# A change to a kernel

A Trainium2 kernel in raw Bass. Each change is traced through the code before it is run; then its result is given, and at the end why.

## The inputs

From the reference program:

~~~python
kernel_name = 'mk_flamingo_gated_d2_seqx_r8_68eb39'
~~~

The reference program's inputs, by name, type and shape:

~~~text
x: float32 [16, 256, 128]
ctx_1024: float32 [16, 1601, 128]
mask_BxS2_bf1: bool [16, 1601]
mask_Bx1xSxS2_ik1: int32 [16, 1, 256, 1601]
g_xattn: float32 [2]
g_ffn: float32 [2]
L0_xattn_Wq: float32 [128, 128]
L0_xattn_bq: float32 [128]
L0_xattn_Wk: float32 [128, 128]
L0_xattn_bk: float32 [128]
L0_xattn_Wv: float32 [128, 128]
L0_xattn_bv: float32 [128]
L0_xattn_Wo: float32 [128, 128]
L0_xattn_bo: float32 [128]
L0_ffn_W_fc: float32 [512, 128]
L0_ffn_ln_w: float32 [512]
L0_ffn_ln_b: float32 [512]
L0_ffn_W_proj: float32 [128, 512]
L1_xattn_Wq: float32 [128, 128]
L1_xattn_Wk: float32 [128, 128]
L1_xattn_Wv: float32 [128, 128]
L1_xattn_Wo: float32 [128, 128]
L1_xattn_bo: float32 [128]
L1_ffn_router_w: float32 [128, 8]
L1_ffn_w1: float32 [8, 128, 256]
L1_ffn_w3: float32 [8, 128, 256]
L1_ffn_w2: float32 [8, 256, 128]
~~~

## The kernel

This version passes the check below. Parts that the changes do not touch are left out, as marked.

~~~python
from contextlib import ExitStack
import concourse.bass as bass
from concourse import mybir
from concourse.alu_op_type import AluOpType as ALU
B, S, D = 16, 256, 128
S2 = 1601
H, DH = 16, 8
P = 128
QT = S // P
KT = -(-S2 // P)
S2P = KT * P
NT = B * QT
FF = 512
NE, FE = 8, 256
HP = H // 2
K_PARTS = (0, 1, 0, 1, 2, 0)
Q_PARTS = (0, 0, 1, 1, 0, 2)
NPROD = len(K_PARTS)
ROWS_OF_HEADS = 2 * DH
MAX_ROW = NPROD * ROWS_OF_HEADS
BIAS_ROW = MAX_ROW + 6
SCALE = float(DH) ** -0.5
LN_EPS = 1e-5
GAMMA_EPS = 1e-6
MASKED = -(2.0 ** 100)
PADDED = -(2.0 ** 120)
F32 = mybir.dt.float32
BF16 = mybir.dt.bfloat16
I32 = mybir.dt.int32
U8 = mybir.dt.uint8
ACT = mybir.ActivationFunctionType
AX = mybir.AxisListType
# ... lines 33 to 63 stand in the diff
        if x_in is not None:
            dve.wait_ge(x_in, 16)
        for t in range(NT):
            nc.vector.bn_stats(bn[:, t, :], x[:, QT + t, :])
        dve.drain()
        for t in range(NT):
            nc.vector.bn_aggr(mv[:, t, :], bn[:, t, :])
        dve.drain()
        nc.vector.tensor_scalar(ve[:], mv[:, :, 1], LN_EPS, None, ALU.add).then_inc(ve_ready, 1)
        dve.wait_ge(rstd_ready, 1)
    def on_gpsimd(pool):
# ... lines 75 to 79 left out
def attention(nc, layer, x, stats, ident, ident_bf, head_of, row_of, d, scratch):
    first = layer == 0
    with ExitStack() as ctx:
        def sb(name, shape, dt):
            return ctx.enter_context(nc.sbuf_tensor(f"a{layer}_{name}", shape, dt))
        def pb(name, shape, dt=F32):
            return ctx.enter_context(nc.psum_tensor(f"a{layer}_{name}", shape, dt))
        def sem(name):
            return ctx.enter_context(nc.semaphore(f"a{layer}_{name}"))
        bn, mv, ve, rstd, minus_half = stats
        kx = sb("kx", [P, 2, HP, S2P], BF16)
        qx = sb("qx", [P, 2, HP, 2, S], BF16)
        vx = sb("vx", [P, 2, KT, H, DH + 1], F32)
        ctxT = sb("ctxT", [P, 2, S2], F32)
        kf = sb("kf", [P, S2], F32)
        kr = sb("kr", [P, S2], F32)
        kparts = sb("kparts", [P, 3, S2], BF16)
        qf = sb("qf", [P, 2, S], F32)
        qr = sb("qr", [P, 2, S], F32)
        qparts = sb("qparts", [P, 3, 2, S], BF16)
        probs = sb("probs", [P, NPB, 2 * S], F32)
        outT = sb("outT", [P, GROUPS, S], F32)
        attn = sb("attn", [P, QT, D], F32)
        attnT = sb("attnT", [P, S], F32)
        rsum = sb("rsum", [P, QT, H], F32)
# ... lines 105 to 111 stand in the diff
        wq = sb("wq", [P, D], F32)
        wk = sb("wk", [P, D], F32)
        wv = sb("wv", [P, D], F32)
        wo = sb("wo", [P, D], F32)
        bo = sb("bo", [P, D], F32)
        gate = sb("gate", [P, 1], F32)
        tgate = sb("tgate", [P, 1], F32)
        bk = sb("bk", [P, 1], F32)
        bq = sb("bq", [P, 1], F32)
        bq2 = sb("bq2", [P, 2], F32)
        if first:
            bv = sb("bv", [P, D], F32)
            keep = sb("keep", [P, S2], BF16)
            all_keep = sb("all_keep", [B, S2], U8)
            ones_kept = sb("ones_kept", [B, S2], BF16)
            bias = sb("bias", [B + 1, S2P], BF16)
        else:
# ... lines 129 to 138 stand in the diff
        x_in = sem("x_in")
        zeroed = sem("zeroed")
        zeros_kept = sem("zeros_kept")
        bias_ready = sem("bias_ready")
        ready = sem("ready")
        ve_ready, rstd_ready = sem("ve_ready"), sem("rstd_ready")
# ... lines 145 to 150 stand in the diff
        shared_dve = sem("shared_dve")
        shared_read = sem("shared_read")
        group_copied = sem("group_copied")
        half_done = sem("half_done")
        parts_in = [sem("parts_in0"), sem("parts_in1")]
        ctx_in = [sem("ctx_in0"), sem("ctx_in1")]
        mask_landed = sem("mask_landed")
        mbias_ready = sem("mbias_ready")
        mbias_free = sem("mbias_free")
        kf_ready = sem("kf_ready")
        km_ready = sem("km_ready")
        khi_ready = sem("khi_ready")
        kr_ready = sem("kr_ready")
        kmid_ready = sem("kmid_ready")
# ... lines 165 to 176 left out
        with nc.Block() as block:
            stats_dve, stats_pool = layer_norm_stats(nc, block, x, bn, mv, ve, rstd, minus_half,
                                                     ve_ready, rstd_ready, x_in if first else None)
            @block.sync
            def _(sp):
                n = 0
                if first:
                    sp.dma_start(x[:, QT:, :], d["x"].rearrange("b (t p) c -> p (b t) c", p=P)).then_inc(x_in, 16)
# ... lines 185 to 194 left out
                sp.wait_ge(zeroed, 1)
                for par in range(2):
                    sp.dma_start(qscr[par, 3].rearrange("p c q -> (p c) q"), qparts[:, 0].rearrange("p j q -> p (j q)"))\
                      .then_inc(zeros_kept, 16)
                if first:
                    sp.wait_ge(bias_ready, 1)
                    sp.dma_start(bscr, bias[:, :]).then_inc(zeros_kept, 16)
                    sp.dma_start(keepscr, ones_kept[:, :]).then_inc(zeros_kept, 16)
                    sp.wait_ge(zeros_kept, 64)
                else:
                    sp.wait_ge(zeros_kept, 32)
# ... lines 206 to 212 stand in the diff
                if first:
                    nc.vector.memset(bias[:], 0.0)
                    dve.drain()
                    nc.vector.memset(bias[:, S2:S2P], PADDED)
                    dve.wait_ge(loaded, 16 * 10)
                    nc.vector.tensor_copy(ones_kept[:, :], all_keep[:, :])
                    nc.vector.tensor_scalar(bias[0:B, 0:S2], all_keep[:, :], -1.0, -MASKED,
                                            ALU.add, ALU.mult)
                    dve.drain()
                    nc.vector.tensor_scalar(bq2[:, :], head_of[:, :], bq[:, 0:1], None, ALU.mult)\
                        .then_inc(bias_ready, 1)
# ... lines 224 to 228 left out
            def _(act):
                act.wait_ge(loaded, 16 * (10 if first else 6))
                nc.scalar.activation(tgate[:, :], gate[:, :], ACT.Tanh)
            @block.gpsimd
            def _(pool):
                nc.gpsimd.memset(qx[:], 0.0)
                nc.gpsimd.memset(vx[:], 0.0)
                if not first:
                    nc.gpsimd.memset(mbiasT[:], 0.0)
                pool.drain()
                nc.gpsimd.memset(vx[:, :, 0:KT - 1, :, DH:DH + 1], 1.0)
                pool.drain()
                nc.gpsimd.memset(vx[0:S2 - (KT - 1) * P, :, KT - 1, :, DH:DH + 1], 1.0)
                pool.drain()
                nc.gpsimd.memset(qx[MAX_ROW:BIAS_ROW + 1], 1.0)
                pool.drain()
                nc.gpsimd.memset(qx[MAX_ROW:BIAS_ROW], 0.0)
                pool.wait_ge(zeroed, 1)
                pool.drain()
                nc.gpsimd.memset(kx[MAX_ROW:BIAS_ROW], 1.0)
                pool.drain()
                stats_pool(pool)
        def pe_body(par, exp, mx_on, prep, vals, epi):
            nxt = 1 - par
            rounds = [0]
            def shared_free():
                if rounds[0]:
                    pe.wait_ge(shared_read, rounds[0])
# ... lines 257 to 263 stand in the diff
                    mm = nc.tensor.matmul(out, ident_bf[:, :],
# ... lines 265 to 301 stand in the diff
                for p in range(HP // 2):
                    for qt in range(QT):
                        o = (p * QT + qt) * P
                        mm = nc.tensor.transpose(shared_bf[0:6, o:o + P],
                                                 nparts[:, qt, p, :, :], ident_bf[:, :])
# ... lines 307 to 321 stand in the diff
                    for g in range(GROUPS):
                        mm = nc.tensor.transpose(shared[:, g * P:(g + 1) * P],
                                                 outT[:, g, qt * P:(qt + 1) * P], ident[:, :])
                    mm.then_inc(shared_dve, 1)
                if exp and u == AT_MAX_B:
                    nmax[0] += 1
                    put_maxima(par, 1, nmax[0])
                if epi and u == AT_EPI_T:
                    pe.wait_ge(attn_ready, 1)
                    shared_free()
                    for qt in range(QT):
                        mm = nc.tensor.transpose(shared[:, qt * P:(qt + 1) * P], attn[:, qt, :], ident[:, :])
                    mm.then_inc(shared_act, 1)
                if epi and u == AT_EPI_W:
                    shared_free()
                    for qt in range(QT):
                        mm = nc.tensor.matmul(shared[:, qt * P:(qt + 1) * P],
                                              attnT[:, qt * P:(qt + 1) * P], wo[:, :], start=True, stop=True)
                    mm.then_inc(shared_dve, 1)
                if prep and u == AT_XN:
                    pe.wait_ge(xn_ready, 1)
                    shared_free()
                    for qt in range(QT):
                        mm = nc.tensor.transpose(shared[:, qt * P:(qt + 1) * P], xn[:, qt, :], ident[:, :])
                    mm.then_inc(shared_act, 1)
                if prep and u == AT_Q:
                    shared_free()
                    nc.tensor.matmul(shared[:, 0:S], wq[:, :], xnT[:, :], start=True, stop=True)\
                        .then_inc(shared_act, 1)
                if prep and u in AT_KP:
                    i = AT_KP.index(u)
                    if i == 0:
                        pe.wait_ge(ctx_in[par], 16)
                        pe.sem_inc(ctx_in[par], -16)
                    shared_free()
                    nc.tensor.matmul(shared[:, 0:KW[i]], wk[:, :], ctxT[:, par, KO[i]:KO[i] + KW[i]],
                                     start=True, stop=True).then_inc(shared_act, 1)
                if mx_on and u == AT_MAX_A:
                    nmax[0] += 1
                    put_maxima(nxt, 0, nmax[0])
                if vals and u in AT_V:
                    shared_free()
                    for t in range(*VT[AT_V.index(u)]):
                        w = min(P, S2 - t * P)
                        o = t % 4 * P
                        mm = nc.tensor.matmul(shared[0:w, o:o + D], ctxT[:, nxt, t * P:t * P + w],
                                              wv[:, :], start=True, stop=True)
                    mm.then_inc(shared_act, 1)
                if vals and not first and u in AT_MASK:
                    shared_free()
                    for t in range(*VT[AT_MASK.index(u)]):
                        w = min(P, S2 - t * P)
                        for qt in range(QT):
                            o = (t % 4 * QT + qt) * P
# ... lines 376 to 390 stand in the diff
            if rounds[0]:
                pe.wait_ge(shared_read, rounds[0])
                pe.sem_inc(shared_read, -rounds[0])
            if nmax[0]:
                pe.sem_inc(nparts_ready, -nmax[0])
            if epi:
                pe.sem_inc(attn_ready, -1)
            if prep:
                pe.sem_inc(xn_ready, -1)
        def act_body(par, exp, mx_on, prep, vals, epi):
            nxt = 1 - par
            rounds = [0]
# ... lines 403 to 430 stand in the diff
                if prep and u == AT_XN:
                    shared_full()
                    nc.scalar.copy(xnT[:, :], shared[:, 0:S]).then_inc(shared_read, 1)
                if prep and u == AT_Q:
                    shared_full()
                    for j in range(2):
                        ins = nc.scalar.activation(qf[:, j, :], shared[:, 0:S], ACT.Identity,
                                                   scale=head_of[:, j:j + 1], bias=bq2[:, j:j + 1])
                    ins.then_inc(shared_read, 1)
                if prep and u == AT_Q_HI:
                    act.wait_ge(parts_free, 1)
                    act.sem_inc(parts_free, -1)
                    act.drain()
                    nc.scalar.copy(qparts[:, 0], qf[:, :, :]).then_inc(qhi_ready, 1)
                if prep and u == AT_Q_MID:
                    act.wait_ge(qr_ready, 1)
                    act.sem_inc(qr_ready, -1)
                    nc.scalar.copy(qparts[:, 1], qr[:, :, :]).then_inc(qmid_ready, 1)
                if prep and u in AT_KP:
                    i = AT_KP.index(u)
                    shared_full()
                    nc.scalar.activation(kf[:, KO[i]:KO[i] + KW[i]], shared[:, 0:KW[i]], ACT.Identity,
# ... lines 453 to 469 stand in the diff
                    shared_full()
                    nc.scalar.copy(vx[0:w, nxt, a:b, :, 0:DH],
                                   shared[0:w, 0:(b - a) * D].rearrange("k (t h e) -> k t h e", h=H, e=DH))\
                        .then_inc(shared_read, 1)
                if vals and not first and u in AT_MASK:
                    a, b = VT[AT_MASK.index(u)]
                    w = min(P, S2 - a * P)
                    shared_full()
                    nc.scalar.copy(mbiasT[0:w, nxt, a:b, :],
# ... lines 479 to 486 stand in the diff
        def dve_body(par, exp, mx_on, prep, vals, epi, b):
            nxt = 1 - par
            rounds = [0]
            def shared_full():
                rounds[0] += 1
                dve.wait_ge(shared_dve, rounds[0])
            def split_maxima(half):
                dve.drain()
                nc.vector.tensor_reduce(nm[:], mx[:, :, 4 * half:4 * half + 4, :, :], AX.X, ALU.max, negate=True)
                dve.drain()
                nc.vector.tensor_copy(nparts[:, :, :, :, 0], nm[:])
                dve.drain()
                nc.vector.tensor_tensor(nr[:], nm[:], nparts[:, :, :, :, 0], ALU.subtract)
                dve.drain()
                nc.vector.tensor_copy(nparts[:, :, :, :, 1], nr[:])
                dve.drain()
                nc.vector.tensor_tensor(nparts[:, :, :, :, 2], nr[:], nparts[:, :, :, :, 1], ALU.subtract)\
                    .then_inc(nparts_ready, 1)
            if exp:
                split_maxima(1)
# ... lines 507 to 524 stand in the diff
                if epi and u in AT_EPI:
                    qt = AT_EPI.index(u)
                    shared_full()
                    full = shared[:, :].rearrange("q (h e) -> q h e", e=32)
                    nc.vector.reciprocal(rsum[:, qt, :], full[:, :, DH])
                    dve.drain()
                    o = attn[:, qt, :].rearrange("q (h e) -> q h e", e=DH)
                    ins = nc.vector.tensor_tensor(o, full[:, :, 0:DH],
                                                  rsum[:, qt, :].unsqueeze(2).broadcast_to([P, H, DH]), ALU.mult)
                    ins.then_inc(shared_read, 1)
                    dve.drain()
                    if first:
                        ins = nc.vector.tensor_tensor(attn[:, qt, :], attn[:, qt, :], bv[:, :], ALU.add)
                        if qt == 1:
                            ins.then_inc(attn_ready, 1)
                    elif qt == 1:
                        dve.drain().then_inc(attn_ready, 1)
                if epi and u == AT_EPI_W:
                    shared_full()
                    nc.vector.tensor_tensor(step[:], shared[:, 0:S].rearrange("q (t c) -> q t c", t=QT),
                                            bo[:, :].unsqueeze(1).broadcast_to([P, QT, D]), ALU.add)\
                        .then_inc(shared_read, 1)
                    dve.drain()
                    at = x[:, bass.ds(b * QT, QT), :]
                    nc.vector.scalar_tensor_tensor(out=at, in0=step[:], scalar=tgate[:, 0:1], in1=at,
                                                   op0=ALU.mult, op1=ALU.add)
                if prep and u == AT_EPI_W + 1:
                    for qt in range(QT):
                        ins = nc.vector.tensor_scalar(xn[:, qt, :],
                                                      x[:, bass.ds((b + 3) * QT + qt, 1), :].rearrange("p a c -> p (a c)"),
                                                      mv[:, bass.ds((b + 2) * QT + qt, 1), 0],
                                                      rstd[:, bass.ds((b + 2) * QT + qt, 1)],
                                                      ALU.subtract, ALU.mult)
                    ins.then_inc(xn_ready, 1)
            if rounds[0]:
                dve.sem_inc(shared_dve, -rounds[0])
            if mx_on:
                dve.sem_inc(rowmax_ready, -CHUNKS)
                if not first:
                    dve.drain().then_inc(mbias_free, 1)
        def pool_body(par, exp, mx_on, prep, vals, epi):
            if not prep:
                return
            if not first:
# ... lines 569 to 572 left out
                for qt in range(QT):
                    ins = nc.gpsimd.tensor_scalar(mbias[:, par, qt, :], mask_in[:, qt, :], 0.0, MASKED,
                                                  ALU.is_equal, ALU.mult)
                ins.then_inc(mbias_ready, 1)
# ... lines 577 to 584 left out
            if first:
                pool.wait_ge(mask_landed, 16)
                pool.sem_inc(mask_landed, -16)
                nc.gpsimd.tensor_tensor(kf[:, :], kf[:, :], keep[:, :], ALU.mult).then_inc(km_ready, 1)
            pool.wait_ge(khi_ready, 1)
            pool.sem_inc(khi_ready, -1)
            if first:
                pool.drain()
            nc.gpsimd.tensor_tensor(kr[:, :], kf[:, :], kparts[:, 0, :], ALU.subtract).then_inc(kr_ready, 1)
            pool.wait_ge(kmid_ready, 1)
            pool.sem_inc(kmid_ready, -1)
            pool.drain()
            nc.gpsimd.tensor_tensor(kparts[:, 2, :], kr[:, :], kparts[:, 1, :], ALU.subtract).then_inc(ksplit, 1)
        def sp_body(par, exp, mx_on, prep, vals, epi, b):
            if prep:
                sp.dma_start(ctxT[:, par, :], d["ctxT"][bass.ds(b + 2, 1)].rearrange("a p k -> p (a k)"))\
                    .then_inc(ctx_in[par], 16)
                if first:
                    sp.dma_start(keep[:, :], keepscr[bass.ds(b + 2, 1), :].broadcast_to([P, S2]))\
# ... lines 604 to 609 left out
                sp.dma_start(qscr[par, 0:3].rearrange("s p c q -> (p c) s q"),
# ... lines 611 to 613 left out
                sp.dma_start(kscr[par].rearrange("s p c k -> (p c) s k"), kparts[:, :, :]).then_inc(staged, 16)
# ... lines 615 to 617 left out
            for half in range(2):
                if exp or mx_on:
                    sp.wait_ge(half_done, half + 1)
                if prep:
                    ps = slice(4 * half, 4 * half + 4)
                    for i in range(NPROD):
                        rows = slice(i * ROWS_OF_HEADS, (i + 1) * ROWS_OF_HEADS)
                        sp.dma_start(kx[rows, par, ps, 0:S2], kscr[par, K_PARTS[i], ps].rearrange("p c k -> c p k"))\
                            .then_inc(parts_in[half], 16)
                        sp.dma_start(qx[rows, par, ps].rearrange("c p j q -> c p (j q)"),
                                     qscr[par, Q_PARTS[i], ps].rearrange("p c q -> c p q"))\
                            .then_inc(parts_in[half], 16)
                    sp.dma_start(qx[MAX_ROW:BIAS_ROW, par, ps].rearrange("c p j q -> c p (j q)"),
                                 qscr[par, 3, ps, 0:6].rearrange("p c q -> c p q")).then_inc(parts_in[half], 16)
                    row = bass.ds(b + 2, 1) if first else slice(B, B + 1)
                    sp.dma_start(kx[BIAS_ROW:BIAS_ROW + 1, par, ps, :],
                                 bscr[row, :].unsqueeze(1).broadcast_to([1, 4, S2P]))\
                        .then_inc(parts_in[half], 16)
            if exp:
                sp.sem_inc(half_done, -2)
            elif mx_on:
                sp.wait_ge(half_done, 3)
                sp.sem_inc(half_done, -3)
        pe = act = dve = pool = sp = None
        before = [(-2, dict(exp=0, mx_on=0, prep=1, vals=0, epi=0)),
                  (-1, dict(exp=0, mx_on=1, prep=1, vals=1, epi=0))]
        steady = dict(exp=1, mx_on=1, prep=1, vals=1, epi=1)
        after = [(B - 2, dict(exp=1, mx_on=1, prep=0, vals=1, epi=1)),
                 (B - 1, dict(exp=1, mx_on=0, prep=0, vals=0, epi=1)),
                 (B, dict(exp=0, mx_on=0, prep=0, vals=0, epi=1))]
        def whole(eng, body, with_batch):
            def one(b, par, flags):
                if with_batch:
                    body(par, b=b, **flags)
                else:
                    body(par, **flags)
            for b, flags in before:
                one(b, b % 2, flags)
            with eng.Fori(0, (B - 2) // 2) as i:
                for par in range(2):
                    one(i * 2 + par, par, steady)
            for b, flags in after:
                one(b, b % 2, flags)
        with nc.Block() as block:
            @block.tensor
# ... lines 663 to 673 stand in the diff
                nonlocal dve
                dve = eng
                whole(eng, dve_body, True)
            @block.gpsimd
            def _(eng):
                nonlocal pool
                pool = eng
                pool.sem_inc(mbias_free, 2)
                whole(eng, pool_body, False)
            @block.sync
            def _(eng):
# ... lines 685 to 689 left out
def ternary_ffn(nc, x, stats, ident, d):
    FC = FF // P
    LANES = 4
    with ExitStack() as ctx:
        def sb(name, shape, dt=F32):
            return ctx.enter_context(nc.sbuf_tensor(f"f0_{name}", shape, dt))
        def sem(name):
            return ctx.enter_context(nc.semaphore(f"f0_{name}"))
# ... lines 698 to 719 left out
        pa = [ctx.enter_context(nc.psum_tensor(f"f0_pa{i}", [P, 512], F32)) for i in range(LANES)]
        pb = [ctx.enter_context(nc.psum_tensor(f"f0_pb{i}", [P, 512], F32)) for i in range(LANES)]
# ... lines 722 to 736 left out
        with nc.Block() as block:
# ... lines 738 to 747 left out
            def _(pe):
# ... lines 749 to 752 left out
                with pe.Fori(0, NT // LANES):
# ... lines 754 to 756 left out
                    for i in range(LANES):
                        pe.wait_ge(xnT_copied, i + 1)
                        nc.tensor.matmul(pb[i][:, :], xnT[:, i, :], w[0][:, :], start=True, stop=True)\
                            .then_inc(fc_ready, 1)
                    for i in range(LANES):
                        pe.wait_ge(hn_ready, i + 1)
                        for c in range(FC):
                            mm = nc.tensor.transpose(pa[i][:, c * P:(c + 1) * P],
                                                     hn[:, i, c * P:(c + 1) * P], ident[:, :])
                        mm.then_inc(hT_ready, 1)
                    for i in range(LANES):
                        pe.wait_ge(hT_copied, i + 1)
                        for c in range(FC):
                            mm = nc.tensor.matmul(pb[i][:, 0:D], hT[:, i, c, :], w[1][:, c, :],
                                                  start=(c == 0), stop=(c == FC - 1))
                        mm.then_inc(proj_ready, 1)
# ... lines 773 to 776 left out
            def _(act):
                act.wait_ge(loaded, 80)
                nc.scalar.activation(tgate[:, :], gate[:, :], ACT.Tanh)
                with act.Fori(0, NT // LANES):
                    for i in range(LANES):
                        act.wait_ge(xnT_ready, i + 1)
                        nc.scalar.copy(xnT[:, i, :], pa[i][:, 0:P]).then_inc(xnT_copied, 1)
                    for i in range(LANES):
                        act.wait_ge(fc_ready, i + 1)
                        nc.scalar.activation(h[:, i, :], pb[i][:, :], ACT.Gelu).then_inc(gelu_ready, 1)
                    for i in range(LANES):
                        act.wait_ge(hT_ready, i + 1)
                        for c in range(FC):
                            ins = nc.scalar.activation(hT[:, i, c, :], pa[i][:, c * P:(c + 1) * P], ACT.Identity,
                                                       scale=lw[:, c:c + 1], bias=lb[:, c:c + 1])
                        ins.then_inc(hT_copied, 1)
# ... lines 793 to 808 left out
            def _(dve):
                nc.vector.memset(ones[:], 1.0)
                dve.wait_ge(loaded, 80)
                for i in range(2):
                    nc.vector.tensor_reduce(part[:, i:i + 1], flat[i], AX.X, ALU.add, apply_absolute_value=True)
                dve.drain().then_inc(mag_ready, 1)
                dve.wait_ge(sums_ready, 1)
                nc.vector.tensor_scalar(gam[:, :], pa[0][:, 0:2], 1.0 / (D * FF), GAMMA_EPS, ALU.mult, ALU.add)
# ... lines 817 to 827 left out
                with dve.Fori(0, NT // LANES) as n:
                    for i in range(LANES):
                        t = n * LANES + i
                        nc.vector.tensor_scalar(xn[:, i, :], x[:, bass.ds(t + QT, 1), :].rearrange("p a c -> p (a c)"),
                                                mv[:, bass.ds(t, 1), 0], rstd[:, bass.ds(t, 1)],
                                                ALU.subtract, ALU.mult).then_inc(xn_ready, 1)
                    for i in range(LANES):
# ... lines 835 to 839 left out
                        nc.vector.tensor_scalar(hve[:, i:i + 1], hmv[:, i, 1:2], LN_EPS, None, ALU.add)\
# ... lines 841 to 844 left out
                    for i in range(LANES):
                        dve.wait_ge(proj_ready, i + 1)
                        at = x[:, bass.ds(n * LANES + i + QT, 1), :].rearrange("p a c -> p (a c)")
                        nc.vector.scalar_tensor_tensor(out=at, in0=pb[i][:, 0:D], scalar=tgate[:, 0:1], in1=at,
                                                       op0=ALU.mult, op1=ALU.add).then_inc(proj_read, 1)
                    for s in (gelu_ready, hrs_ready, proj_ready):
                        dve.sem_inc(s, -LANES)
def expert_ffn(nc, x, stats, ident, d, out):
# ... lines 853 to 856 left out
    with ExitStack() as ctx:
        def sb(name, shape, dt=F32):
            return ctx.enter_context(nc.sbuf_tensor(f"f1_{name}", shape, dt))
        def pb(name):
            return ctx.enter_context(nc.psum_tensor(f"f1_{name}", [P, 512], F32))
        def sem(name):
            return ctx.enter_context(nc.semaphore(f"f1_{name}"))
# ... lines 864 to 887 left out
        pt = pb("pt")
        pg = [pb("pg0"), pb("pg1")]
        pu = [pb("pu0"), pb("pu1")]
        po = [pb("po0"), pb("po1")]
# ... lines 892 to 910 left out
        with nc.Block() as block:
# ... lines 912 to 932 left out
            def _(pe):
                pe.wait_ge(loaded, 96)
                with pe.Fori(0, NG):
                    pe.wait_ge(xn_ready, 1)
                    for i in range(TT):
                        mm = nc.tensor.transpose(pt[:, i * P:(i + 1) * P], xn[:, i, :], ident[:, :])
                    mm.then_inc(xnT_ready, 1)
                    pe.wait_ge(xnT_copied, 1)
                    for i in range(TT):
                        mm = nc.tensor.matmul(pt[:, i * NE:(i + 1) * NE], xnT[:, i * P:(i + 1) * P], router[:, :],
                                              start=True, stop=True)
                    mm.then_inc(logits_ready, 1)
                    for e in range(NE + 1):
# ... lines 946 to 953 left out
                        if e > 0:
# ... lines 955 to 958 left out
                            for i in range(TT):
                                for c in range(FC):
                                    mm = nc.tensor.matmul(po[f % 2][:, i * P:(i + 1) * P],
                                                          hT[:, (f * FC + c) % 4, i * P:(i + 1) * P],
                                                          w2[:, f, c, :], start=(c == 0), stop=(c == FC - 1))
                            mm.then_inc(expert_ready, 1)
# ... lines 965 to 970 left out
            def _(act):
                act.wait_ge(loaded, 96)
                nc.scalar.activation(tgate[:, :], gate[:, :], ACT.Tanh)
                with act.Fori(0, NG):
                    act.wait_ge(xnT_ready, 1)
                    nc.scalar.copy(xnT[:, :], pt[:, :]).then_inc(xnT_copied, 1)
                    for k in range(NC):
# ... lines 978 to 981 left out
                        if k == 1:
                            act.wait_ge(lead_ready, 1)
                            nc.scalar.activation(th[:, :, :], lead[:, :, :], ACT.Tanh, scale=0.5).then_inc(th_ready, 1)
# ... lines 985 to 992 left out
            def tiles(dve, n, half):
                for i in range(TT):
                    t = n * TT + i
                    ins = nc.vector.tensor_scalar(xn[:, i, :], x[:, bass.ds(t + QT, 1), :].rearrange("p a c -> p (a c)"),
                                                  mv[:, bass.ds(t, 1), 0], rstd[:, bass.ds(t, 1)],
                                                  ALU.subtract, ALU.mult)
                ins.then_inc(xn_ready, 1)
# ... lines 1000 to 1009 left out
                nc.vector.tensor_tensor(gt[:], gt[:], eq[:], ALU.add)
                dve.drain()
                nc.vector.tensor_reduce(rank[:], gt[:], AX.X, ALU.add)
# ... lines 1013 to 1017 left out
                nc.vector.tensor_reduce(both[:], picked[:], AX.X, ALU.add)
# ... lines 1019 to 1022 left out
                for e in range(NE + 1):
                    for c in range(FC if e < NE else 0):
# ... lines 1025 to 1027 left out
                        if k == 2:
                            dve.wait_ge(th_ready, 1)
                            nc.vector.tensor_scalar(th[:], th[:], 0.5, 0.5, ALU.mult, ALU.add)
# ... lines 1031 to 1038 left out
                    if e > 0:
                        f = e - 1
                        dve.wait_ge(expert_ready, f + 1)
                        for i in range(TT):
                            src, dst, wt = po[f % 2][:, i * P:(i + 1) * P], acc[:, i, :], comb[:, i, f:f + 1]
                            if f == 0:
                                ins = nc.vector.tensor_scalar(dst, src, wt, None, ALU.mult)
                            else:
                                ins = nc.vector.scalar_tensor_tensor(out=dst, in0=src, scalar=wt, in1=dst,
                                                                     op0=ALU.mult, op1=ALU.add)
                        ins.then_inc(expert_read, 1)
                        dve.drain()
                dve.wait_ge(res_free, half + 1)
                nc.vector.scalar_tensor_tensor(out=res[:, half], in0=acc[:], scalar=tgate[:, 0:1],
                                               in1=x[:, bass.ds(n * TT + QT, TT), :], op0=ALU.mult, op1=ALU.add)\
# ... lines 1054 to 1060 left out
            def _(dve):
# ... lines 1062 to 1064 left out
                with dve.Fori(0, NG // 2) as n:
                    for half in range(2):
                        tiles(dve, n * 2 + half, half)
                    dve.sem_inc(res_free, -2)
def flamingo(nc, d, out):
    with ExitStack() as ctx:
        def sb(name, shape, dt=F32):
            return ctx.enter_context(nc.sbuf_tensor(name, shape, dt))
        x = sb("x", [P, NT + QT, D])
# ... lines 1074 to 1078 left out
        row_of = sb("row_of", [6, 2])
        kscr = nc.dram_tensor("key_parts", [2, 3, HP, 2 * DH, S2], BF16, kind="Internal").ap()
        qscr = nc.dram_tensor("query_parts", [2, 4, HP, 2 * DH, 2 * S], BF16, kind="Internal").ap()
        bscr = nc.dram_tensor("key_bias", [B + 1, S2P], BF16, kind="Internal").ap()
        keepscr = nc.dram_tensor("key_mask", [B, S2], BF16, kind="Internal").ap()
        consts_in = ctx.enter_context(nc.semaphore("consts_in"))
        with nc.Block() as block:
            @block.sync
            def _(sp):
                sp.dma_start(ident[:, :], d["ident"]).then_inc(consts_in, 16)
                sp.dma_start(head_of[:, :], d["head_of"]).then_inc(consts_in, 16)
                sp.dma_start(row_of[:, :], d["row_of"]).then_inc(consts_in, 16)
                sp.wait_ge(consts_in, 48)
            @block.vector
            def _(dve):
                nc.vector.memset(x[:, 0:QT, :], 0.0)
# ... lines 1095 to 1097 left out
        attention(nc, 0, x, stats, ident, ident_bf, head_of, row_of, {
# ... lines 1099 to 1104 left out
        attention(nc, 1, x, stats, ident, ident_bf, head_of, row_of, {
# ... lines 1106 to 1110 left out
def kernel(**inputs):
# ... lines 1112 to 1116 left out
    layout = {
# ... lines 1118 to 1131 left out
        "head_of": (rows[:, None] // DH % 2 == np.arange(2)).astype(np.float32),
        "row_of": (np.arange(6)[:, None] // 3 == np.arange(2)).astype(np.float32),
# ... lines 1134 to 1141 left out
    out = nc.dram_tensor("out_x", (B, S, D), F32, kind="ExternalOutput").ap()
# ... lines 1143 to 1145 left out
~~~

## The check

Each version is built for the chip and then run in the instruction-level simulator with its race detector on. The run must end, and the outputs must be finite and agree with the reference within bounds. A version can fail by a data race, a semaphore race, a deadlock, NaN or inf, wrong values, a read of memory that it has not written, or a refusal by the build. The simulator fills memory that was never written with NaN and refuses most reads of bytes that still belong to an earlier tile.

## Change 1, to the kernel above

~~~diff
--- before.py
+++ after.py
@@ -33,31 +33,32 @@
 GROUPS = HP // 2
 UNITS = GROUPS * KT * 2
 HALF = UNITS // 2
-CHUNKS = HP * 2 * QT * 2
-C0 = 801
-PV_LAG = 2
+KW = (401, 400, 400, 400)
+KO = (0, 401, 801, 1201)
+CHUNKS = HP * 2 * QT * 4
+LAG = 3
+NSB = 3
 NPB = 4
+NRB = 2
 def chunk_slot(n):
-    return n * 100 // CHUNKS
+    return n * 101 // CHUNKS
 def chunks_at(u):
     return [n for n in range(CHUNKS) if chunk_slot(n) == u]
 def unit(u):
     g, r = divmod(u, 2 * KT)
     return g, r // 2, 2 * g + r % 2, r % 2
-AT_EPI = (2, 6)
-AT_MAX_B = 10
-AT_EPI_T = 14
-AT_EPI_W = 18
-AT_XN = 22
-AT_Q = 26
-AT_KP = (30, 33, 36, 39)
-AT_MAX_A = 56
-AT_V = (60, 64, 68, 72)
-AT_MASK = (76, 80, 84, 88)
-AT_Q_HI, AT_Q_MID = 29, 33
-AT_K_HI, AT_K_MID = 47, 54
-KW = (401, 400, 400, 400)
-KO = (0, 401, 801, 1201)
+AT_EPI = (6, 9)
+AT_MAX_B = 12
+AT_EPI_T = 18
+AT_EPI_W = 21
+AT_XN = 25
+AT_Q = 28
+AT_KP = (31, 34, 37, 40)
+AT_MAX_A = 54
+AT_V = (60, 63, 66, 69)
+AT_MASK = (72, 76, 80, 84)
+AT_Q_HI, AT_Q_MID = 30, 36
+AT_K_HI, AT_K_MID = 44, 56
 VT = ((0, 4), (4, 8), (8, 12), (12, 13))
 def layer_norm_stats(nc, block, x, bn, mv, ve, rstd, minus_half, ve_ready, rstd_ready, x_in=None):
     def on_vector(dve):
@@ -105,7 +106,7 @@
         step = sb("step", [P, QT, D], F32)
         xn = sb("xn", [P, QT, D], F32)
         xnT = sb("xnT", [P, S], F32)
-        mx = sb("mx", [P, QT, HP, 2, 2], F32)
+        mx = sb("mx", [P, QT, HP, 2, 4], F32)
         nm = sb("nm", [P, QT, HP // 2, 2], F32)
         nr = sb("nr", [P, QT, HP // 2, 2], F32)
         nparts = sb("nparts", [P, QT, HP // 2, 2, 3], BF16)
@@ -129,10 +130,10 @@
             mask_in = sb("mask_in", [P, QT, S2], I32)
             mbias = sb("mbias", [P, 2, QT, S2], BF16)
             mbiasT = sb("mbiasT", [P, 2, KT, S], BF16)
-            masked = sb("masked", [P, 2, C0], BF16)
-        rowmax = [pb(f"rowmax{i}", [P, 1024]) for i in range(2)]
-        scores = [pb(f"scores{i}", [P, 512]) for i in range(2)]
-        pv = pb("pv", [P, 512])
+            masked = sb("masked", [P, 2, KW[0]], BF16)
+        rowmax = [pb(f"rowmax{i}", [P, 512]) for i in range(NRB)]
+        scores = [pb(f"scores{i}", [P, 512]) for i in range(NSB)]
+        pv = [pb(f"pv{i}", [P, 512]) for i in range(2)]
         shared = pb("shared", [P, 512])
         shared_bf = shared[:, :].bitcast(BF16)
         loaded = sem("loaded")
@@ -145,6 +146,8 @@
         scores_ready = sem("scores_ready")
         probs_ready = sem("probs_ready")
         probs_used = sem("probs_used")
+        tail_ready = sem("tail_ready")
+        tail_used = sem("tail_used")
         rowmax_ready = sem("rowmax_ready")
         rowmax_read = sem("rowmax_read")
         shared_act = sem("shared_act")
@@ -206,7 +209,9 @@
             @block.vector
             def _(dve):
                 nc.vector.memset(kx[:], 0.0)
-                nc.vector.memset(pv[:], 0.0)
+                nc.vector.memset(pv[0][:], 0.0)
+                nc.vector.memset(pv[1][:], 0.0)
+                nc.vector.memset(probs[:], 1.0)
                 nc.vector.memset(outT[:], 1.0)
                 dve.drain()
                 nc.vector.memset(qparts[:], 0.0).then_inc(zeroed, 1)
@@ -257,7 +262,7 @@
                 rounds[0] += 1
             def qk(u):
                 g, t, p, _ = unit(u)
-                out = scores[u % 2][:, :]
+                out = scores[u % NSB][:, :]
                 mm = nc.tensor.matmul(out, kx[:, par, p, t * P:(t + 1) * P], qx[:, par, p, :, :],
                                       start=True, stop=first)
                 if not first:
@@ -265,37 +270,36 @@
                                           mbiasT[:, par, t:t + 1, :].broadcast_to([P, 2, S]),
                                           start=False, stop=True)
                 mm.then_inc(scores_ready, 1)
-            def values(u):
+            def values(u, of=par):
                 g, t, p, a = unit(u)
-                if t == 0 and a == 0 and g > 0:
-                    pe.wait_ge(group_copied, g)
+                if t == 0 and a == 0:
+                    if g == 0:
+                        pe.wait_ge(group_copied, GROUPS - 1)
+                    if g >= 2:
+                        pe.wait_ge(group_copied, g - 1)
                 for j in range(2):
                     row = 32 * (2 * a + j)
-                    mm = nc.tensor.matmul(pv[row:row + DH + 1, 0:S], vx[:, par, t, 2 * p + j, :],
+                    mm = nc.tensor.matmul(pv[g % 2][row:row + DH + 1, 0:S], vx[:, of, t, 2 * p + j, :],
                                           probs[:, u % NPB, j * S:(j + 1) * S],
                                           start=(t == 0), stop=(t == KT - 1), skip_group_check=True)
-                    if j == 0 and u in (HALF - 2, UNITS - 2):
+                    if j == 0 and u in (HALF - LAG + 1, UNITS - LAG - 1):
                         mm.then_inc(half_done, 1)
-                mm.then_inc(probs_used, 1)
+                mm.then_inc(probs_used if u < UNITS - LAG else tail_used, 1)
             def chunk(n):
-                p, j, qt, c = n // 8, n // 4 % 2, n // 2 % 2, n % 2
+                p, j, qt, c = n // 16, n // 8 % 2, n // 4 % 2, n % 4
                 if n == 0:
                     pe.wait_ge(parts_in[0], NPARTS_DMA)
                     pe.sem_inc(parts_in[0], -NPARTS_DMA)
                 if n == CHUNKS // 2:
                     pe.wait_ge(parts_in[1], NPARTS_DMA)
                     pe.sem_inc(parts_in[1], -NPARTS_DMA)
-                if n >= 2:
-                    pe.wait_ge(rowmax_read, n - 1)
-                lhs = qx[:, nxt, p, j, qt * P:(qt + 1) * P]
-                lo, hi = (0, C0) if c == 0 else (C0, S2)
-                for o in range(lo, hi, 512):
-                    w = min(512, hi - o)
-                    mm = nc.tensor.matmul(rowmax[n % 2][:, o - lo:o - lo + w], lhs,
-                                          kx[:, nxt, p, o:o + w], start=True, stop=True)
-                    if not exp and o == lo and n in (1, CHUNKS // 2 + 1):
-                        mm.then_inc(half_done, 1)
-                mm.then_inc(rowmax_ready, 1)
+                if n >= NRB:
+                    pe.wait_ge(rowmax_read, n - NRB + 1)
+                nc.tensor.matmul(rowmax[n % NRB][:, 0:KW[c]], qx[:, nxt, p, j, qt * P:(qt + 1) * P],
+                                 kx[:, nxt, p, KO[c]:KO[c] + KW[c]], start=True, stop=True)\
+                    .then_inc(rowmax_ready, 1)
+                if not exp and n in (1, CHUNKS // 2 + 1):
+                    pe.drain().then_inc(half_done, 1)
             def put_maxima(par_of, half, waits):
                 pe.wait_ge(nparts_ready, waits)
                 shared_free()
@@ -307,15 +311,24 @@
                 mm.then_inc(shared_act, 1)
             nmax = [0]
             for u in range(UNITS):
+                if epi and u < LAG:
+                    pe.wait_ge(tail_ready, min(u + 2, LAG))
+                    if u == LAG - 1:
+                        pe.sem_inc(tail_ready, -LAG)
+                if exp and u >= LAG:
+                    pe.wait_ge(probs_ready, u - LAG + 1)
                 if exp:
-                    if u >= 2:
-                        pe.wait_ge(probs_ready, u - 1)
                     qk(u)
                 if mx_on:
                     for n in chunks_at(u):
                         chunk(n)
-                if exp and u >= PV_LAG:
-                    values(u - PV_LAG)
+                if epi and u < LAG:
+                    values(UNITS - LAG + u, nxt)
+                if exp and u >= LAG:
+                    values(u - LAG)
+                if epi and u == AT_EPI[0]:
+                    pe.wait_ge(group_copied, GROUPS)
+                    pe.sem_inc(group_copied, -GROUPS)
                 if epi and u in AT_EPI:
                     qt = AT_EPI.index(u)
                     shared_free()
@@ -376,15 +389,10 @@
                             mm = nc.tensor.transpose(shared_bf[0:w, o:o + P],
                                                      mbias[:, nxt, qt, t * P:t * P + w], ident_bf[:, :])
                     mm.then_inc(shared_act, 1)
-            if exp:
-                for u in range(UNITS - PV_LAG, UNITS):
-                    pe.wait_ge(probs_ready, u + 1)
-                    values(u)
-                pe.wait_ge(group_copied, GROUPS)
-                pe.sem_inc(probs_ready, -UNITS)
-                pe.sem_inc(group_copied, -GROUPS)
             if mx_on and not exp:
                 pe.drain().then_inc(half_done, 1)
+            if exp:
+                pe.sem_inc(probs_ready, -(UNITS - LAG))
             if mx_on:
                 pe.wait_ge(rowmax_read, CHUNKS)
                 pe.sem_inc(rowmax_read, -CHUNKS)
@@ -403,28 +411,41 @@
             def shared_full():
                 rounds[0] += 1
                 act.wait_ge(shared_act, rounds[0])
-            def put_maxima(par_of, half):
-                shared_full()
-                src = shared_bf[0:6, 0:1024].rearrange("r (p q) -> r p q", q=S)
-                for j in range(2):
-                    ins = nc.scalar.activation(
-                        qx[MAX_ROW:BIAS_ROW, par_of, 4 * half:4 * half + 4, j, :], src, ACT.Copy,
-                        scale=row_of[0:6, j:j + 1])
-                ins.then_inc(shared_read, 1)
+            def put_maxima(par_of, half, i):
+                if i == 0:
+                    shared_full()
+                j, pp = i // 2, i % 2
+                ins = nc.scalar.activation(
+                    qx[MAX_ROW:BIAS_ROW, par_of, 4 * half + 2 * pp:4 * half + 2 * pp + 2, j, :],
+                    shared_bf[0:6, 512 * pp:512 * (pp + 1)].rearrange("r (p q) -> r p q", q=S), ACT.Copy,
+                    scale=row_of[0:6, j:j + 1])
+                if i == 3:
+                    ins.then_inc(shared_read, 1)
             def group(g):
-                act.wait_ge(probs_used, 2 * KT * (g + 1))
-                nc.scalar.copy(outT[:, g, :], pv[:, 0:S]).then_inc(group_copied, 1)
+                if g < GROUPS - 1:
+                    act.wait_ge(probs_used, 2 * KT * (g + 1))
+                else:
+                    act.wait_ge(tail_used, LAG)
+                    act.sem_inc(tail_used, -LAG)
+                nc.scalar.copy(outT[:, g, :], pv[g % 2][:, 0:S]).then_inc(group_copied, 1)
+            if epi:
+                act.wait_ge(probs_used, UNITS - LAG)
+                act.sem_inc(probs_used, -(UNITS - LAG))
             for u in range(UNITS):
                 if exp:
                     act.wait_ge(scores_ready, u + 1)
                     if u >= NPB:
                         act.wait_ge(probs_used, u - NPB + 1)
-                    nc.scalar.activation(probs[:, u % NPB, :], scores[u % 2][:, :], ACT.Exp, scale=SCALE)\
-                        .then_inc(probs_ready, 1)
-                    if u > PV_LAG and (u - PV_LAG) % (2 * KT) == 2 * KT - 1:
-                        group((u - PV_LAG) // (2 * KT))
-                if exp and u == AT_MAX_B:
-                    put_maxima(par, 1)
+                    elif epi and u:
+                        act.wait_ge(tail_used, u)
+                    nc.scalar.activation(probs[:, u % NPB, :], scores[u % NSB][:, :], ACT.Exp, scale=SCALE)\
+                        .then_inc(probs_ready if u < UNITS - LAG else tail_ready, 1)
+                if epi and u == NPB - 1:
+                    group(GROUPS - 1)
+                if exp and u > LAG + 1 and (u - LAG - 1) % (2 * KT) == 2 * KT - 1:
+                    group((u - LAG - 1) // (2 * KT))
+                if exp and AT_MAX_B <= u < AT_MAX_B + 4:
+                    put_maxima(par, 1, u - AT_MAX_B)
                 if epi and u == AT_EPI_T:
                     shared_full()
                     nc.scalar.copy(attnT[:, :], shared[:, 0:S]).then_inc(shared_read, 1)
@@ -453,17 +474,24 @@
                                          bias=bk[:, 0:1]).then_inc(shared_read, 1)
                     if i == 3:
                         act.drain().then_inc(kf_ready, 1)
-                if prep and u == AT_K_HI:
-                    if first:
+                if prep and AT_K_HI <= u < AT_K_HI + 4:
+                    i = u - AT_K_HI
+                    if first and i == 0:
                         act.wait_ge(km_ready, 1)
                         act.sem_inc(km_ready, -1)
-                    nc.scalar.copy(kparts[:, 0, :], kf[:, :]).then_inc(khi_ready, 1)
-                if prep and u == AT_K_MID:
-                    act.wait_ge(kr_ready, 1)
-                    act.sem_inc(kr_ready, -1)
-                    nc.scalar.copy(kparts[:, 1, :], kr[:, :]).then_inc(kmid_ready, 1)
-                if mx_on and u == AT_MAX_A:
-                    put_maxima(nxt, 0)
+                    ins = nc.scalar.copy(kparts[:, 0, KO[i]:KO[i] + KW[i]], kf[:, KO[i]:KO[i] + KW[i]])
+                    if i == 3:
+                        ins.then_inc(khi_ready, 1)
+                if prep and AT_K_MID <= u < AT_K_MID + 4:
+                    i = u - AT_K_MID
+                    if i == 0:
+                        act.wait_ge(kr_ready, 1)
+                        act.sem_inc(kr_ready, -1)
+                    ins = nc.scalar.copy(kparts[:, 1, KO[i]:KO[i] + KW[i]], kr[:, KO[i]:KO[i] + KW[i]])
+                    if i == 3:
+                        ins.then_inc(kmid_ready, 1)
+                if mx_on and AT_MAX_A <= u < AT_MAX_A + 4:
+                    put_maxima(nxt, 0, u - AT_MAX_A)
                 if vals and u in AT_V:
                     a, b = VT[AT_V.index(u)]
                     w = min(P, S2 - a * P)
@@ -479,8 +507,6 @@
                                    shared_bf[0:w, 0:(b - a) * S].rearrange("k (t q) -> k t q", q=S))\
                         .then_inc(shared_read, 1)
             if exp:
-                group(GROUPS - 1)
-                act.sem_inc(probs_used, -UNITS)
                 act.sem_inc(scores_ready, -UNITS)
             if rounds[0]:
                 act.sem_inc(shared_act, -rounds[0])
@@ -507,18 +533,17 @@
             for u in range(UNITS):
                 if mx_on:
                     for n in chunks_at(u):
-                        p, j, qt, c = n // 8, n // 4 % 2, n // 2 % 2, n % 2
-                        lo, hi = (0, C0) if c == 0 else (C0, S2)
+                        p, j, qt, c = n // 16, n // 8 % 2, n // 4 % 2, n % 4
                         dve.wait_ge(rowmax_ready, n + 1)
-                        src, dst = rowmax[n % 2][:, 0:hi - lo], mx[:, qt, p, j, c:c + 1]
+                        src, dst = rowmax[n % NRB][:, 0:KW[c]], mx[:, qt, p, j, c:c + 1]
                         if first:
                             nc.vector.tensor_reduce(dst, src, AX.X, ALU.max).then_inc(rowmax_read, 1)
                         else:
                             if n == 0:
                                 dve.wait_ge(mbias_ready, 1)
                                 dve.sem_inc(mbias_ready, -1)
-                            nc.vector.tensor_tensor_reduce(masked[:, n % 2, 0:hi - lo], src, mbias[:, nxt, qt, lo:hi],
-                                                           1.0, PADDED, ALU.add, ALU.max, dst)\
+                            nc.vector.tensor_tensor_reduce(masked[:, n % 2, 0:KW[c]], src,
+                                                           mbias[:, nxt, qt, KO[c]:KO[c] + KW[c]], 1.0, PADDED, ALU.add, ALU.max, dst)\
                                 .then_inc(rowmax_read, 1)
                     if CHUNKS // 2 - 1 in chunks_at(u):
                         split_maxima(0)
@@ -663,11 +688,14 @@
             def _(eng):
                 nonlocal pe
                 pe = eng
+                pe.sem_inc(probs_used, UNITS - LAG)
                 whole(eng, pe_body, False)
             @block.scalar
             def _(eng):
                 nonlocal act
                 act = eng
+                act.sem_inc(tail_ready, LAG)
+                act.sem_inc(group_copied, GROUPS - 1)
                 whole(eng, act_body, False)
             @block.vector
             def _(eng):
~~~

### Trace

1. Hunks in order.
- Constants: CHUNKS becomes 8·2·2·4 = 128, LAG 3, NSB 3, NRB 2, C0 is gone, AT_* slots move.
- mx's last dim is 4; masked is KW[0] = 401 wide.
- PSUM: rowmax 2×[P,512], scores 3, pv 2, shared 1.
- New semaphores tail_ready and tail_used.
- Memsets of pv[0], pv[1] and probs.
- PE: `qk` slot u % NSB; `values` takes `of`, and has new group_copied waits and new half_done units; `chunk` is one matmul; the last three values units move into the next batch.
- ACT: put_maxima and the K copies are cut into four; `group` is changed; new waits.
- DVE: new chunk indices. Start: three credit increments.

2. PSUM space. 512 fp32 is one 2 KiB bank, so 2+3+2+1 = 8 banks, exactly all of them. A chunk is at most 401 columns, inside a bank. SBUF: mx grows by 256 bytes in both layers; masked shrinks by 1600 bytes in layer 1, the larger layer. Space closes.

3. Is any reader of C0 or PV_LAG left? Chunk, masked, DVE and ACT all use KW/KO or LAG in the printed lines. KO+KW tiles 0..1601 as 401, 801, 1201, 1601. The chunk decode n//16, n//8%2, n//4%2, n%4 covers 8·2·2·4 on both PE and DVE.

4. Scores reuse. qk(u) writes slot u%3 last read by exp(u-3), and waits `probs_ready, u - LAG + 1`, e.g. u=50 needs 48 = exps 0..47. At u=103 it needs 101, and probs_ready receives exactly exps 0..100. Across batches, unit 102 used slot 0 and 103 slot 1. qk(0) waits tail_ready 2 (exp 102), qk(1) waits 3 (exp 103), qk(2) reuses slot 2 of exp 101. No overwrite under the reader.

5. Probs reuse. exp(u), u≥4, waits probs_used u-3, so values(u-4) is done. exp(0) takes slot 0, last used by unit 100; ACT has waited probs_used 101 at the batch head. exp(1), (2), (3) take slots 1, 2, 3 of units 101, 102, 103 and wait tail_used 1, 2, 3. All four slots are covered.

6. Do the tail values read the right data? `values(UNITS - LAG + u, nxt)` uses the previous parity's vx. ACT rewrites vx[:, nxt] only from u=60, after shared_act from later PE work; TensorE matmuls complete in program order by the Trainium skill's TensorE page. Tail unit 101+u needs tail_ready u+1, and the wait gives min(u+2, 3).

7. pv banks. g=0 starts at loop 3 into pv[0]; the wait for 3 means the previous group 2 is copied. g=1 starts at loop 29 into pv[1]; the wait for GROUPS at loop 6 precedes it, so group 3 is copied. g=2 waits 1, g=3 waits 2. ACT copies at u=29, 55, 81, and group 3 at the next batch's u=3. Is a bank read while written? During the copy of group 0 PE writes pv[1]; group 2 is held by the wait. The Trainium skill's PSUM page makes a same-bank, same-quadrant overlap an error, and these waits exclude it.

8. Semaphore sums over 17 epi batches (0..16) and 16 exp batches. tail_ready: 3 credit + 48 = 51 = 17·3. probs_used: 101 + 16·101 = 17·101. group_copied: 3 + 16·3 + 17 = 68 = 17·4. tail_used: 51 up, 51 down. All end at zero.

9. Do clears race? PE's group_copied −4 at loop 6 follows the wait for 4; the next copy needs values(25), issued later. ACT's probs_used −101 precedes exp(0), on which values(0) depends. probs_ready −101 precedes the next qk(0) on PE. scores_ready: the next qk(0) waits only for exp 102, so it may increment to 105 while ACT has yet to wait for 104. qk(103) completes before it, so the wait's meaning holds, and ACT's −104 leaves 1 for its own next wait. Only one engine increments it; no wrong release follows.

10. First trip, b=0. Tails run on dummy data: probs 1.0, vx[:,1] still memset (b=-1 filled vx[:,0]), pv[1] zero. start is false. The PSUM page says a zero seed is safe whether the bit is set or clear. Denominator rows get ones from t=12 in all four quadrants, 65 at least, and outT groups 0..2 hold 1.0. The reciprocal is finite, and the result lands in x rows 0..1, the pad. Partitions between the nine-row outputs were memset, so group's 128-partition copy reads no unwritten bytes.

11. Deadlock at the head? PE loop 0 needs old exps and, for chunk 0, the `parts_in[0]` DMAs of the previous batch; ACT exp(1) needs the tail of loop 0; PE loop 3 needs exp(0) and old copies; ACT u=3 needs qk(3), issued before values(0), and tail 2. PE loop 6 then needs ACT's u=3. The chain always points backward.

12. half_done. Unit 50 runs at loop 53, after qk(51), the last reader of half 0; chunk 64 (slot 50) has already cleared parts_in[1]. Unit 100 runs at loop 103 after qk(103). Each fires once per exp batch, matching −2. Without exp, chunks 1 and 65 drain and signal, plus the end: three, matching SP's −3.

13. Maxima. Chunk 63 sits in slot 49, so split_maxima(0) precedes use at 54. The four ACT pieces (12..15, 54..57) keep the bank until i==3 signals shared_read; the next shared users on ACT are 18 and 60. The pieces cover p pairs and j correctly. qk(52) waits for exp 49, after the writes at 15. In the batch after b=-1, PE's closing wait on shared_read orders them.

14. K pieces: copies at 44..47 and 56..59 span all columns; khi_ready and kmid_ready come with the last piece on an in-order engine. kf was drained at u=40. K_MID's wait on kr_ready blocks ACT only on Pool, fed at 47. Pool lines 577–584 are left out; the printed order Q_HI 30, Q_MID 36, kf_ready 40 keeps the old sequence.

15. Epilogue order: PE and ACT see shared rounds as 12, 18, 25, 28, 31.., 54, 60.., 72..; DVE sees 6, 9, 21. xn is written at 22 and used at 25. The two sides agree.

16. Forecast: no fault found. The riskiest new access is the tail of one batch running under the next batch's first units, on pv[1] and the probs slots; `act.wait_ge(tail_used, u)` and `pe.wait_ge(group_copied, GROUPS)` close it. What remains is the early scores_ready increment under a strict checker. A pass is expected.

Verdict before the run: it passes the check (chance of passing: 85 in 100).

### Result

The version passed the check.

## Why change 1 passed

A near version failed with a semaphore race:

~~~text
SemaphoreRace: PE (I-2824) waits for semaphore $110 a0_probs_ready >= 1, which no subset of the updates the detector knows of satisfies: on hardware the wait may never pass.
~~~

From that version to this one (the hunks that bear on the fault; 2 others are left out):

~~~diff
--- before.py
+++ after.py
@@ -147,4 +147,6 @@
         probs_ready = sem("probs_ready")
         probs_used = sem("probs_used")
+        tail_ready = sem("tail_ready")
+        tail_used = sem("tail_used")
         rowmax_ready = sem("rowmax_ready")
         rowmax_read = sem("rowmax_read")
@@ -311,7 +313,7 @@
             for u in range(UNITS):
                 if epi and u < LAG:
-                    pe.wait_ge(probs_ready, UNITS - LAG + 1 + max(u, min(u + 1, LAG - 1)))
-                if u == LAG and epi:
-                    pe.sem_inc(probs_ready, -UNITS)
+                    pe.wait_ge(tail_ready, min(u + 2, LAG))
+                    if u == LAG - 1:
+                        pe.sem_inc(tail_ready, -LAG)
                 if exp and u >= LAG:
                     pe.wait_ge(probs_ready, u - LAG + 1)
@@ -390,4 +392,6 @@
             if mx_on and not exp:
                 pe.drain().then_inc(half_done, 1)
+            if exp:
+                pe.sem_inc(probs_ready, -(UNITS - LAG))
             if mx_on:
                 pe.wait_ge(rowmax_read, CHUNKS)
@@ -426,11 +437,10 @@
                     if u >= NPB:
                         act.wait_ge(probs_used, u - NPB + 1)
-                    elif epi:
-                        act.wait_ge(probs_used, UNITS - NPB + 1 + u)
+                    elif epi and u:
+                        act.wait_ge(tail_used, u)
                     nc.scalar.activation(probs[:, u % NPB, :], scores[u % NSB][:, :], ACT.Exp, scale=SCALE)\
-                        .then_inc(probs_ready, 1)
+                        .then_inc(probs_ready if u < UNITS - LAG else tail_ready, 1)
                 if epi and u == NPB - 1:
                     group(GROUPS - 1)
-                    act.sem_inc(probs_used, -UNITS)
                 if exp and u > LAG + 1 and (u - LAG - 1) % (2 * KT) == 2 * KT - 1:
                     group((u - LAG - 1) // (2 * KT))
@@ -685,5 +695,5 @@
                 nonlocal act
                 act = eng
-                act.sem_inc(probs_ready, UNITS)
+                act.sem_inc(tail_ready, LAG)
                 act.sem_inc(group_copied, GROUPS - 1)
                 whole(eng, act_body, False)
~~~

The weakest place is the batch boundary. PE now issues `qk(0)` to `qk(2)` of the next batch before it has finished with the last three exps of the old one. Any count that spans the boundary can therefore mix old and new increments.

The near version kept one count. PE waited on `probs_ready` for 103, 104 and 104, and ran `pe.sem_inc(probs_ready, -UNITS)` at `u == LAG`, after its own early `qk` calls had enabled new exps that increment the same semaphore. Nothing orders those increments with the clear. The refused wait, `a0_probs_ready >= 1`, is likely the one at `u == LAG`, where `u - LAG + 1` is 1. The message prints the wait but no line of code.

The passing version splits the count. Exps 101 to 103 go to `tail_ready`, and `probs_ready` receives exactly 101. The last wait in the loop is for 101, and `pe.sem_inc(probs_ready, -(UNITS - LAG))` follows it. The next batch's exps depend on `qk` matmuls that PE issues later, so no new increment can come before that clear.

The rule is the message's: some set of known updates must satisfy the wait. How the detector chooses those updates is not shown.

On a chip. No chip run of this version is shown, and a pass in the simulator leaves that open.

The trace in hindsight. The forecast was right. Steps 8 and 9 decided it. In step 8, `tail_ready` recounts to 3 + 16·3 = 51 = 17·3. In step 9, "probs_ready −101 precedes the next qk(0) on PE" is exactly what the near version lacked.

Step 16 ranked the `pv[1]` and probs slots as riskiest, while the near version's failure lay in the semaphore clear that step 9 had already closed. The doubt in steps 9 and 16 about early `scores_ready` increments is settled as far as the wait for 104 goes: they come from PE after `qk(103)`, so they are ordered after the increments which that wait counts, and that is safe. Why the checker accepted the `scores_ready` clear beside them while refusing `probs_ready` is not shown. Step 14 rested partly on left-out Pool lines.

To carry over. When work is carried over a loop boundary, check that each uncounted increment is ordered after the wait or after the increments that the wait counts. Where, as in this kernel, only the engine that clears a semaphore waits on it and its increments come from engine instructions or `sync` DMAs, a clear is safe when it comes after a wait for exactly the cleared count and before the instruction that enables the next increment, though `scores_ready` passed without the second part. Giving the carried-over part its own semaphore is one way to get that order.
